# A change to a kernel

A Trainium2 kernel in raw Bass for eight cores. Each change is traced through the code before it is run; then its result is given, and at the end why.

## The inputs

From the reference program:

~~~python
kernel_name = 'mk_recurrent_d1_jaxref_1024_73f9ab'
def setup_inputs(seed: int = 0):
    np.random.seed(seed)
    _w = jnp.asarray
    def _L0_attn_setup():
        import jax, jax.numpy as jnp
        import numpy as np
        BS, L, D, N = (4, 2048, 1024, 16)
        key = jax.random.key(seed)
        ks = jax.random.split(key, 8)
        s = 1.0 / np.sqrt(D)
        x = jax.random.normal(ks[0], (BS, L, D), dtype=jnp.float32)
        W1 = jax.random.uniform(ks[1], (D, D), jnp.float32, -s, s)
        b1 = jax.random.uniform(ks[2], (D,), jnp.float32, -s, s)
        W2 = jax.random.uniform(ks[3], (D, N), jnp.float32, -s, s)
        b2 = jax.random.uniform(ks[4], (N,), jnp.float32, -s, s)
        W3 = jax.random.uniform(ks[5], (D, N), jnp.float32, -s, s)
        b3 = jax.random.uniform(ks[6], (N,), jnp.float32, -s, s)
        A = jax.random.normal(ks[7], (D, N), jnp.float32) * np.sqrt(2.0 / (D + N))
        return {'x': x, 'W1': W1, 'b1': b1, 'W2': W2, 'b2': b2, 'W3': W3, 'b3': b3, 'A': A}
    _L0_attn_in = _L0_attn_setup()
    def _L0_ffn_setup():
        import jax, jax.numpy as jnp
        import numpy as np
        IN_FEATURES = 1024
        ACT_BITS = 4
        def _hadamard(size: int) -> np.ndarray:
            h = np.array([[1.0]], dtype=np.float64)
            while h.shape[0] < size:
                h = np.block([[h, h], [h, -h]])
            return (h / np.sqrt(size)).astype(np.float32)
        def _quantize_activations(x, bits=ACT_BITS):
            pos = 2 ** (bits - 1) - 1
            neg = 2 ** (bits - 1)
            scale = jnp.clip(jnp.max(jnp.abs(jax.lax.stop_gradient(x)), axis=-1, keepdims=True), 1e-05) / pos
            q = jnp.clip(jnp.round(x / scale), -neg, pos) * scale
            return x + jax.lax.stop_gradient(q - x)
        def _ternary_quantize_ste(w):
            scale = jnp.clip(jnp.mean(jnp.abs(jax.lax.stop_gradient(w)), axis=1, keepdims=True), 1e-05)
            n = w / scale
            tern = jnp.where(n > 0.5, 1.0, jnp.where(n < -0.5, -1.0, 0.0))
            q = tern * scale
            return w + jax.lax.stop_gradient(q - w)
        key = jax.random.key(seed)
        k1, k2 = jax.random.split(key)
        x = jax.random.normal(k1, (8, 8192, IN_FEATURES), dtype=jnp.float32)
        bound = 1.0 / np.sqrt(IN_FEATURES)
        weight = jax.random.uniform(k2, (1024, IN_FEATURES), dtype=jnp.float32, minval=-bound, maxval=bound)
        return {'x': x, 'weight': weight}
    _L0_ffn_in = _L0_ffn_setup()
    _d = {
        "L0_attn_x": _L0_attn_in["x"],
        "L0_attn_W1": _L0_attn_in["W1"],
        "L0_attn_b1": _L0_attn_in["b1"],
        "L0_attn_W2": _L0_attn_in["W2"],
        "L0_attn_b2": _L0_attn_in["b2"],
        "L0_attn_W3": _L0_attn_in["W3"],
        "L0_attn_b3": _L0_attn_in["b3"],
        "L0_attn_A": _L0_attn_in["A"],
        "L0_ffn_weight": _L0_ffn_in["weight"],
    }
    _x0 = _d["L0_attn_x"]
    _d["L0_attn_x"] = jax.random.normal(jax.random.fold_in(jax.random.key(seed), 1), (2, 16384, 1024), dtype=_x0.dtype)
    del _x0
    return _d
~~~

## The kernel

This version passes the check below.

~~~python
import numpy as np
import ml_dtypes
from contextlib import ExitStack
import concourse.bass as bass
import concourse.mybir as mybir
from concourse.bass_utils import run_bass_kernel_spmd
F32 = mybir.dt.float32
BF16 = mybir.dt.bfloat16
F16 = mybir.dt.float16
AF = mybir.ActivationFunctionType
ALU = mybir.AluOpType
AX = mybir.AxisListType
NCORES = 8
DM = 1024
TPC = 32768 // NCORES
NT = TPC // 128
KC = 8
F = 4
LAG = 3
NX = 14
NXN = F + 3
NXT = F + 2
NQT = F + LAG + 1
NQD = 5
NP = 4
NS = 8
D_TAIL = NT - 2
T0 = 4
GROUPS = ((0, 1, 2), (3, 4, 5), (6, 7))
def _hadamard256_packed():
    h = np.array([[1.0]], dtype=np.float64)
    while h.shape[0] < 256:
        h = np.block([[h, h], [h, -h]])
    h = (h / 32.0).astype(np.float32)
    packed = h.reshape(2, 128, 256).transpose(1, 0, 2).reshape(128, 512)
    return np.ascontiguousarray(np.concatenate([packed, np.eye(128)], axis=1)).astype(np.float16)
def build_nc(nt=NT):
    nc = bass.Bass("TRN2", target_bir_lowering=False)
    x_hbm = nc.dram_tensor("x", [nt * 128, DM], F32, kind="ExternalInput").ap()
    w1_hbm = nc.dram_tensor("w1", [DM, DM], F32, kind="ExternalInput").ap()
    w23_hbm = nc.dram_tensor("w23", [DM, 32], F32, kind="ExternalInput").ap()
    b1_hbm = nc.dram_tensor("b1r", [1, DM], F32, kind="ExternalInput").ap()
    b23_hbm = nc.dram_tensor("b23r", [1, 32], F32, kind="ExternalInput").ap()
    wf_hbm = nc.dram_tensor("wf", [DM, DM], F32, kind="ExternalInput").ap()
    h_hbm = nc.dram_tensor("hpk", [128, 640], F16, kind="ExternalInput").ap()
    out_hbm = nc.dram_tensor("out", [nt * 128, DM], F32, kind="ExternalOutput").ap()
    with ExitStack() as es:
        S = lambda n, sh, dt: es.enter_context(nc.sbuf_tensor(n, sh, dt))
        SEM = lambda n: es.enter_context(nc.semaphore(n))
        W1c = [S(f"W1c{i}", [128, DM], BF16) for i in range(KC)]
        ternT = S("ternT", [128, KC * DM], BF16)
        Hs = S("Hs", [128, 640], F16)
        W23s = S("W23s", [128, KC * 32], BF16)
        w1r = S("w1r", [128, DM], BF16)
        w23r = S("w23r", [128, 32], BF16)
        c160 = S("c160", [128, 1], F32)
        ceps = S("ceps", [128, 1], F32)
        tgt = [S(f"tgt{i}", [128, DM], BF16) for i in range(2)]
        tlt = [S(f"tlt{i}", [128, DM], BF16) for i in range(2)]
        absum = [S(f"absum{i}", [128, 1], F32) for i in range(KC)]
        sw = [S(f"sw{i}", [128, 1], F32) for i in range(KC)]
        nsw = [S(f"nsw{i}", [128, 1], F32) for i in range(KC)]
        swh = [S(f"swh{i}", [128, 1], F32) for i in range(KC)]
        nswh = [S(f"nswh{i}", [128, 1], F32) for i in range(KC)]
        xb = [S(f"xb{i}", [128, DM], F32) for i in range(NX)]
        st6 = [S(f"st6_{i}", [128, 12], F32) for i in range(2)]
        mv = [S(f"mv{i}", [128, 2], F32) for i in range(4)]
        lnv = [S(f"lnv{i}", [128, 1], F32) for i in range(2)]
        rs = [S(f"rs{i}", [128, 1], F32) for i in range(4)]
        nm = [S(f"nm{i}", [128, 1], F32) for i in range(4)]
        xn = [S(f"xn{i}", [128, DM], F16) for i in range(NXN)]
        xnT = [S(f"xnT{i}", [128, DM], F16) for i in range(NXT)]
        uv = S("uv", [128, DM], F16)
        wq = [S(f"wq{i}", [128, DM], F16) for i in range(2)]
        mx = S("mx", [128, 1], F32)
        nsa = [S(f"nsa{i}", [128, 1], F32) for i in range(NS)]
        ninv = [S(f"ninv{i}", [128, 1], F32) for i in range(2)]
        cw = S("cw", [128, 16], F32)
        bc = S("bc", [128, 16], F32)
        dot = [S(f"dot{i}", [128, 1], F32) for i in range(2)]
        ncc = [S(f"ncc{i}", [128, 1], F32) for i in range(NS)]
        xqm = [S(f"xqm{i}", [128, DM], BF16) for i in range(2)]
        xqb = [S(f"xqb{i}", [128, DM], BF16) for i in range(2)]
        xqT = [S(f"xqT{i}", [128, DM], BF16) for i in range(NQT)]
        ez = S("ez", [128, DM], F32)
        delta = [S(f"delta{i}", [128, DM], F16) for i in range(2)]
        qd = [S(f"qd{i}", [128, DM], F16) for i in range(NQD)]
        eo = S("eo", [128, DM], F32)
        lo = S("lo", [128, DM], F32)
        sg = [S(f"sg{i}", [128, DM], F16) for i in range(2)]
        p = [S(f"p{i}", [128, DM], F32) for i in range(NP)]
        wfst = [p[0], p[1], p[2], p[3], eo, lo, xb[NX - 2], xb[NX - 1]]
        psZ = es.enter_context(nc.psum_tensor("psZ", [128, DM], F32))
        psH = es.enter_context(nc.psum_tensor("psH", [128, DM], F32))
        psO = [es.enter_context(nc.psum_tensor(f"psO{i}", [128, DM], F32)) for i in range(2)]
        sHS = SEM("sHS"); sW23 = SEM("sW23"); sB1 = SEM("sB1"); sB23 = SEM("sB23"); sR1 = SEM("sR1"); sR23 = SEM("sR23")
        sW1 = [SEM(f"sW1_{i}") for i in range(KC)]
        sWF = [SEM(f"sWF_{i}") for i in range(KC)]
        sX = [SEM(f"sX_{i}") for i in range(NX)]
        sXNT = [SEM(f"sXNT_{i}") for i in range(NXT)]
        sXQT = [SEM(f"sXQT_{i}") for i in range(NQT)]
        sST = [SEM(f"sST_{i}") for i in range(NP)]
        sSE = [SEM(f"sSE_{i}") for i in range(nt - D_TAIL)]
        pZ = SEM("pZ"); pO = SEM("pO"); pB = SEM("pB"); pH = SEM("pH"); pT = SEM("pT"); pX = SEM("pX")
        aXN = SEM("aXN"); aLV = SEM("aLV"); aRS = SEM("aRS"); aEZ = SEM("aEZ"); aLZ = SEM("aLZ")
        aRD = SEM("aRD"); aEO = SEM("aEO"); aLO = SEM("aLO"); aSG = SEM("aSG"); aAB = SEM("aAB"); aTE = SEM("aTE"); aXT = SEM("aXT")
        vK = SEM("vK"); vSR1 = SEM("vSR1"); vSR23 = SEM("vSR23"); vON = SEM("vON"); vCW = SEM("vCW"); vDOT = SEM("vDOT"); vU = SEM("vU"); vW = SEM("vW"); vP = SEM("vP")
        vQ = SEM("vQ"); vQS = SEM("vQS"); vMX = SEM("vMX"); vNS = SEM("vNS"); vNI = SEM("vNI"); vNC = SEM("vNC")
        vST = SEM("vST"); vMV = SEM("vMV"); vNM = SEM("vNM"); vSH = SEM("vSH"); vD = SEM("vD")
        vSW = SEM("vSW"); vSWH = SEM("vSWH"); vTG = SEM("vTG")
        gD = SEM("gD")
        W23s3 = W23s[:].rearrange("p (c n) -> p c n", c=KC)
        ternT3 = ternT[:].rearrange("p (c n) -> p c n", c=KC)
        T3 = lambda b: b[:].rearrange("p (c n) -> p c n", c=KC)
        def wait_xnt(eng, t):
            if t < T0:
                eng.wait_ge(aXT, t + 1)
            else:
                eng.wait_ge(sXNT[t % NXT], 16 * len([u for u in range(T0, t + 1) if u % NXT == t % NXT]))
        block = es.enter_context(nc.Block())
        @block.sync
        def _(sp):
            for c in range(-F - 5, nt):
                t = c + F - 1
                if 0 <= t < nt:
                    sp.wait_ge(vSH, t + 1)
                    if t >= NQT:
                        sp.wait_ge(pO, t - NQT + 1)
                    sp.dma_start(out=T3(xqT[t % NQT]), in_=T3(xqb[t % 2]),
                                 transpose=True).then_inc(sXQT[t % NQT], 16)
                t = c + F + 1
                if T0 <= t < nt:
                    sp.wait_ge(aXN, t + 1)
                    if t >= NXT:
                        sp.wait_ge(pZ, t - NXT + 1)
                    sp.dma_start(out=T3(xnT[t % NXT]), in_=T3(xn[t % NXN]),
                                 transpose=True).then_inc(sXNT[t % NXT], 16)
                t = c + F + 5
                if 0 <= t < nt:
                    if t >= NX:
                        sp.wait_ge(gD, t - NX + 1)
                    elif t >= NX - 2:
                        sp.wait_ge(vTG, 2 * KC)
                    sp.dma_start(out=xb[t % NX][:], in_=x_hbm[t * 128:(t + 1) * 128, :]).then_inc(sX[t % NX], 16)
                    if t == 0:
                        sp.dma_start(out=Hs[:], in_=h_hbm[:]).then_inc(sHS, 16)
            for t in range(D_TAIL, nt):
                sp.wait_ge(vD, t - D_TAIL + 1)
                sp.dma_start(out=out_hbm[t * 128:(t + 1) * 128, :],
                             in_=p[t % NP][:]).then_inc(sSE[t - D_TAIL], 16)
            for s in sSE:
                sp.wait_ge(s, 16)
        @block.tensor
        def _(pe):
            def z1(t):
                xT = xnT[t % NXT]
                wait_xnt(pe, t)
                if t == 0:
                    pe.wait_ge(vDOT, 1)
                    for ic in range(KC):
                        if ic == 0:
                            pe.wait_ge(sB1, 16)
                        else:
                            pe.wait_ge(vSR1, ic + 1)
                        for h in range(2):
                            last = pe.matmul(psZ[:, h * 512:(h + 1) * 512], xT[:, ic * 128:(ic + 1) * 128],
                                             W1c[ic][:, h * 512:(h + 1) * 512], start=(ic == 0), stop=(ic == KC - 1))
                    last.then_inc(pZ, 1)
                    return
                for h in range(2):
                    if h == 1:
                        pe.wait_ge(vDOT, t + 1)
                    for ic in range(KC):
                        last = pe.matmul(psZ[:, h * 512:(h + 1) * 512], xT[:, ic * 128:(ic + 1) * 128],
                                         W1c[ic][:, h * 512:(h + 1) * 512], start=(ic == 0), stop=(ic == KC - 1))
                last.then_inc(pZ, 1)
            def o3(t, h):
                o = psO[t % 2]
                if h == 0:
                    if t == 0:
                        pe.wait_ge(aTE, KC)
                    pe.wait_ge(sXQT[t % NQT], 16 * (t // NQT + 1))
                    if t >= 2:
                        pe.wait_ge(vP, t - 1)
                for ic in range(KC):
                    last = pe.matmul(o[:, h * 512:(h + 1) * 512], xqT[t % NQT][:, ic * 128:(ic + 1) * 128],
                                     ternT[:, ic * DM + h * 512:ic * DM + (h + 1) * 512],
                                     start=(ic == 0), stop=(ic == KC - 1))
                if h == 1:
                    last.then_inc(pO, 1)
            def bcm(t):
                wait_xnt(pe, t)
                pe.wait_ge(vON, t + 1)
                if t == 0:
                    pe.wait_ge(sB23, 16)
                else:
                    pe.wait_ge(aEZ, t)
                for ic in range(KC):
                    last = pe.matmul(psZ[:, 512:544], xnT[t % NXT][:, ic * 128:(ic + 1) * 128],
                                     W23s[:, ic * 32:(ic + 1) * 32], start=(ic == 0), stop=(ic == KC - 1))
                last.then_inc(pB, 1)
            def xh(t):
                pe.wait_ge(vW, t + 1)
                if t >= 1:
                    pe.wait_ge(aRD, t)
                for a in range(4):
                    for k in range(2):
                        last = pe.matmul(psH[:, a * 256:(a + 1) * 256],
                                         wq[t % 2][:, (2 * a + k) * 128:(2 * a + k + 1) * 128],
                                         Hs[:, k * 256:(k + 1) * 256], start=(k == 0), stop=(k == 1))
                last.then_inc(pH, 1)
            def turn(oc):
                pe.wait_ge(vTG, 2 * oc + 2)
                if oc >= 2:
                    pe.wait_ge(aTE, oc - 1)
                elif oc == 0:
                    pe.wait_ge(aXT, T0)
                for ic in range(KC):
                    sl = slice(ic * 128, (ic + 1) * 128)
                    pe.matmul(psO[oc % 2][:, sl], tgt[oc % 2][:, sl], Hs[:, 512:640], start=True, stop=False)
                    last = pe.matmul(psO[oc % 2][:, sl], tlt[oc % 2][:, sl], Hs[:, 512:640], start=False, stop=True)
                last.then_inc(pT, 1)
            def turn_x(t):
                pe.wait_ge(aXN, t + 1)
                if t == 0:
                    pe.wait_ge(sHS, 16)
                if t >= 2:
                    pe.wait_ge(aXT, t - 1)
                for ic in range(KC):
                    sl = slice(ic * 128, (ic + 1) * 128)
                    last = pe.matmul(psO[t % 2][:, sl], xn[t % NXN][:, sl], Hs[:, 512:640], start=True, stop=True)
                last.then_inc(pX, 1)
            for c in range(-F - 1, nt + LAG):
                if 0 <= c + F + 1 < T0:
                    turn_x(c + F + 1)
                if 0 <= c < nt:
                    z1(c)
                if 0 <= c - LAG < nt:
                    o3(c - LAG, 0)
                if 0 <= c + 1 < nt:
                    bcm(c + 1)
                if 0 <= c - LAG < nt:
                    o3(c - LAG, 1)
                if 0 <= c + F < nt:
                    xh(c + F)
                if 0 <= c < len(GROUPS):
                    for oc in GROUPS[c]:
                        turn(oc)
        @block.scalar
        def _(ac):
            ac.preload_act_table_set("natural_log_exp_and_others")
            for c in range(-F - 2, nt + LAG):
                t = c + F - 1
                if 0 <= t < nt:
                    ac.wait_ge(vNI, t + 1)
                    if t >= 2:
                        ac.wait_ge(vSH, t - 1)
                    ac.activation(xqm[t % 2][:], psH[:], AF.Identity, scale=ninv[t % 2][:],
                                  bias=c160[:]).then_inc(aRD, 1)
                t = c
                if 0 <= t < nt:
                    ac.wait_ge(pZ, t + 1)
                    ac.activation(ez[:], psZ[:], AF.Exp).then_inc(aEZ, 1)
                    ac.wait_ge(aEZ, t + 1)
                    if t >= 2:
                        ac.wait_ge(vQ, t - 1)
                    ac.activation(delta[t % 2][:], ez[:], AF.Ln, bias=1.0).then_inc(aLZ, 1)
                t = c + F + 1
                if 0 <= t < nt:
                    ac.wait_ge(vNM, t + 1)
                    if t >= NXN:
                        ac.wait_ge(vQ, t - NXN + 1)
                    ac.activation(xn[t % NXN][:], xb[t % NX][:], AF.Identity,
                                  bias=nm[t % 4][:], scale=rs[t % 4][:]).then_inc(aXN, 1)
                if 0 <= t < T0:
                    ac.wait_ge(pX, t + 1)
                    ac.activation(xnT[t % NXT][:], psO[t % 2][:], AF.Copy).then_inc(aXT, 1)
                t = c + F + 2
                if 0 <= t < nt:
                    if t == 0:
                        ac.wait_ge(vK, 2)
                    ac.wait_ge(vMV, t + 1)
                    ac.activation(lnv[t % 2][:], mv[t % 4][:, 1:2], AF.Ln, bias=ceps[:]).then_inc(aLV, 1)
                    ac.wait_ge(aLV, t + 1)
                    ac.activation(rs[t % 4][:], lnv[t % 2][:], AF.Exp, scale=-0.5).then_inc(aRS, 1)
                t = c - LAG
                if 0 <= t < nt:
                    ac.wait_ge(pO, t + 1)
                    ac.activation(eo[:], psO[t % 2][:], AF.Exp, scale=nsa[t % NS][:]).then_inc(aEO, 1)
                    ac.wait_ge(aEO, t + 1)
                    ac.activation(lo[:], eo[:], AF.Ln, bias=1.0).then_inc(aLO, 1)
                    ac.wait_ge(aLO, t + 1)
                    if t >= 2:
                        ac.wait_ge(vQS, t - 1)
                    ac.activation(sg[t % 2][:], lo[:], AF.Exp, scale=-1.0).then_inc(aSG, 1)
                if 0 <= c < len(GROUPS):
                    for oc in GROUPS[c]:
                        ac.wait_ge(sWF[oc], 16)
                        if oc >= 2:
                            ac.wait_ge(aAB, oc - 1)
                        ac.activation(sg[oc % 2][:], wfst[oc][:], AF.Abs, accum_out=absum[oc][:]).then_inc(aAB, 1)
                    for oc in GROUPS[c]:
                        ac.wait_ge(pT, oc + 1)
                        ac.activation(ternT3[:, :, oc * 128:(oc + 1) * 128], T3(psO[oc % 2]),
                                      AF.Copy).then_inc(aTE, 1)
        @block.vector
        def _(dv):
            dv.memset(c160[:], 160.0).then_inc(vK, 1)
            dv.memset(ceps[:], 1e-5).then_inc(vK, 1)
            def stats(t, half):
                if half == 0:
                    dv.wait_ge(sX[t % NX], 16 * (t // NX + 1))
                dv.bn_stats(st6[t % 2][:, 6 * half:6 * half + 6],
                            xb[t % NX][:, 512 * half:512 * half + 512]).then_inc(vST, 1)
            def aggr(t):
                dv.wait_ge(vST, 2 * t + 2)
                dv.bn_aggr(mv[t % 4][:], st6[t % 2][:]).then_inc(vMV, 1)
            def negmean(t):
                dv.wait_ge(aRS, t + 1)
                dv.tensor_scalar(nm[t % 4][:], mv[t % 4][:, 0:1], rs[t % 4][:], -1.0,
                                 ALU.mult, ALU.mult).then_inc(vNM, 1)
            def stage1(t):
                xT = xnT[t % NXT]
                wait_xnt(dv, t)
                dv.tensor_tensor(uv[:, 0:512], xT[:, 0:512], xT[:, 512:DM], ALU.add).then_inc(vU, 1)
                dv.tensor_tensor(uv[:, 512:DM], xT[:, 0:512], xT[:, 512:DM], ALU.subtract).then_inc(vU, 1)
            def stage2(t):
                u3 = uv[:].rearrange("p (a b n) -> p a b n", a=2, b=2)
                w3 = wq[t % 2][:].rearrange("p (a b n) -> p a b n", a=2, b=2)
                dv.wait_ge(vU, 2 * t + 2)
                if t >= 2:
                    dv.wait_ge(pH, t - 1)
                dv.tensor_tensor(w3[:, :, 0, :], u3[:, :, 0, :], u3[:, :, 1, :], ALU.add)
                dv.tensor_tensor(w3[:, :, 1, :], u3[:, :, 0, :], u3[:, :, 1, :], ALU.subtract).then_inc(vW, 1)
                dv.memset(xnT[t % NXT][0:1, 0:128], 1.0).then_inc(vON, 1)
            def less_row0(ic):
                if ic == 0:
                    dv.wait_ge(sR1, 16)
                dv.wait_ge(sW1[ic], 16)
                dv.tensor_tensor(W1c[ic][:], W1c[ic][:], w1r[:], ALU.subtract).then_inc(vSR1, 1)
            def prep(oc):
                w = wfst[oc]
                dv.wait_ge(aAB, oc + 1)
                dv.tensor_scalar(sw[oc][:], absum[oc][:], 1.0 / DM, 1e-5, ALU.mult, ALU.max).then_inc(vSW, 1)
                dv.wait_ge(vSW, oc + 1)
                dv.tensor_single_scalar(swh[oc][:], sw[oc][:], 0.5, ALU.mult).then_inc(vSWH, 1)
                dv.tensor_single_scalar(nswh[oc][:], sw[oc][:], -0.5, ALU.mult).then_inc(vSWH, 1)
                dv.tensor_single_scalar(nsw[oc][:], sw[oc][:], -1.0, ALU.mult).then_inc(vSWH, 1)
                dv.wait_ge(vSWH, 3 * oc + 3)
                if oc >= 2:
                    dv.wait_ge(pT, oc - 1)
                dv.tensor_scalar(tgt[oc % 2][:], w[:], swh[oc][:], sw[oc][:], ALU.is_gt, ALU.mult).then_inc(vTG, 1)
                dv.tensor_scalar(tlt[oc % 2][:], w[:], nswh[oc][:], nsw[oc][:], ALU.is_lt, ALU.mult).then_inc(vTG, 1)
            for c in range(-F - 3, nt + LAG + 1):
                t = c
                if 0 <= t < nt:
                    dv.wait_ge(pB, t + 1)
                    dv.tensor_copy(cw[:], psZ[:, 528:544]).then_inc(vCW, 1)
                    dv.wait_ge(vCW, t + 1)
                    dv.scalar_tensor_tensor(bc[:], psZ[:, 512:528], 1.0, cw[:], ALU.mult, ALU.mult,
                                            accum_out=dot[t % 2][:]).then_inc(vDOT, 1)
                t = c + F - 1
                if 0 <= t < nt:
                    dv.wait_ge(pH, t + 1)
                    dv.tensor_reduce(mx[:], psH[:], AX.X, ALU.max, apply_absolute_value=True).then_inc(vMX, 1)
                    dv.wait_ge(vMX, t + 1)
                    dv.tensor_scalar(nsa[t % NS][:], mx[:], 1e-5, -1.0 / 7.0, ALU.max, ALU.mult).then_inc(vNS, 1)
                    dv.wait_ge(vNS, t + 1)
                    dv.reciprocal(ninv[t % 2][:], nsa[t % NS][:]).then_inc(vNI, 1)
                t = c + F
                if 0 <= t < nt:
                    stage1(t)
                    stage2(t)
                t = c - 1
                if 0 <= t < nt:
                    dv.wait_ge(aLZ, t + 1)
                    dv.tensor_tensor(qd[t % NQD][:], xn[t % NXN][:], delta[t % 2][:], ALU.mult).then_inc(vQ, 1)
                t = c - 1 - LAG
                if 0 <= t < nt:
                    dv.wait_ge(aSG, t + 1)
                    dv.wait_ge(vQ, t + 1)
                    dv.tensor_tensor(qd[t % NQD][:], qd[t % NQD][:], sg[t % 2][:], ALU.mult).then_inc(vQS, 1)
                t = c + F - 1
                if 0 <= t < nt:
                    dv.wait_ge(aRD, t + 1)
                    if t >= 2:
                        dv.wait_ge(sXQT[(t - 2) % NQT], 16 * ((t - 2) // NQT + 1))
                    dv.tensor_scalar(xqb[t % 2][:], xqm[t % 2][:], -160.0, -1.0, ALU.add, ALU.mult).then_inc(vSH, 1)
                t = c - 1 - LAG
                if 0 <= t < nt:
                    dv.wait_ge(vQS, t + 1)
                    dv.wait_ge(vNC, t + 1)
                    if t >= NP:
                        dv.wait_ge(sST[t % NP], 16 * (t // NP))
                    dv.scalar_tensor_tensor(p[t % NP][:], psO[t % 2][:], ncc[t % NS][:], qd[t % NQD][:],
                                            ALU.mult, ALU.mult).then_inc(vP, 1)
                    if t >= D_TAIL:
                        dv.wait_ge(vP, t + 1)
                        dv.tensor_tensor(p[t % NP][:], xb[t % NX][:], p[t % NP][:], ALU.subtract).then_inc(vD, 1)
                t = c + F + 3
                if 0 <= t < nt:
                    stats(t, 0)
                    stats(t, 1)
                t = c
                if 0 <= t < nt:
                    dv.wait_ge(vDOT, t + 1)
                    dv.tensor_scalar(ncc[t % NS][:], dot[t % 2][:], nsa[t % NS][:], None,
                                     ALU.mult).then_inc(vNC, 1)
                if 0 <= c + F + 3 < nt:
                    aggr(c + F + 3)
                if 0 <= c + F + 2 < nt:
                    negmean(c + F + 2)
                if c == -3:
                    dv.wait_ge(sW23, 16)
                    dv.wait_ge(sR23, 16)
                    dv.tensor_tensor(W23s3, W23s3, w23r[:].unsqueeze(1).broadcast_to([128, KC, 32]),
                                     ALU.subtract).then_inc(vSR23, 1)
                    less_row0(0)
                if c == -2:
                    for ic in range(1, 4):
                        less_row0(ic)
                if c == -1:
                    for ic in range(4, KC):
                        less_row0(ic)
                if 0 <= c < len(GROUPS):
                    for oc in GROUPS[c]:
                        prep(oc)
        @block.gpsimd
        def _(g):
            g.dma_start(out=W23s3, in_=w23_hbm.rearrange("(c p) n -> p c n", p=128)).then_inc(sW23, 16)
            g.dma_start(out=w23r[:], in_=w23_hbm[0:1, :].broadcast_to([128, 32])).then_inc(sR23, 16)
            g.dma_start(out=w1r[:], in_=w1_hbm[0:1, :].broadcast_to([128, DM])).then_inc(sR1, 16)
            g.wait_ge(sX[1], 16)
            for ic in range(KC):
                g.dma_start(out=W1c[ic][:], in_=w1_hbm[ic * 128:(ic + 1) * 128, :]).then_inc(sW1[ic], 16)
            g.wait_ge(vSR23, 1)
            g.dma_start(out=W23s[0:1, 0:32], in_=b23_hbm[:]).then_inc(sB23, 16)
            g.wait_ge(vSR1, 1)
            g.dma_start(out=W1c[0][0:1, :], in_=b1_hbm[:]).then_inc(sB1, 16)
            for oc in range(KC):
                if oc >= 2:
                    g.wait_ge(pH, oc // 2 + 2)
                g.dma_start(out=wfst[oc][:], in_=wf_hbm[oc * 128:(oc + 1) * 128, :]).then_inc(sWF[oc], 16)
            for t in range(D_TAIL):
                g.wait_ge(vP, t + 1)
                g.tensor_tensor(p[t % NP][:], xb[t % NX][:], p[t % NP][:], ALU.subtract).then_inc(gD, 1)
                g.wait_ge(gD, t + 1)
                g.dma_start(out=out_hbm[t * 128:(t + 1) * 128, :], in_=p[t % NP][:]).then_inc(sST[t % NP], 16)
            for s in range(NP):
                g.wait_ge(sST[s], 16 * len(range(s, D_TAIL, NP)))
    return nc
_CACHE = {}
def kernel(L0_attn_x, L0_attn_W1, L0_attn_b1, L0_attn_W2, L0_attn_b2,
           L0_attn_W3, L0_attn_b3, L0_attn_A, L0_ffn_weight):
    del L0_attn_A
    x = np.ascontiguousarray(np.asarray(L0_attn_x, dtype=np.float32).reshape(32768, DM))
    W1 = np.ascontiguousarray(np.asarray(L0_attn_W1, dtype=np.float32))
    W23 = np.ascontiguousarray(np.concatenate(
        [np.asarray(L0_attn_W2, dtype=np.float32), np.asarray(L0_attn_W3, dtype=np.float32)], axis=1))
    b1r = np.ascontiguousarray(np.asarray(L0_attn_b1, dtype=np.float32).reshape(1, DM))
    b23r = np.ascontiguousarray(np.concatenate(
        [np.asarray(L0_attn_b2, dtype=np.float32), np.asarray(L0_attn_b3, dtype=np.float32)]).reshape(1, 32))
    wf = np.ascontiguousarray(np.asarray(L0_ffn_weight, dtype=np.float32))
    if "nc" not in _CACHE:
        _CACHE["nc"] = build_nc()
        _CACHE["hpk"] = _hadamard256_packed()
    nc = _CACHE["nc"]
    common = dict(w1=W1, w23=W23, b1r=b1r, b23r=b23r, wf=wf, hpk=_CACHE["hpk"])
    in_maps = [dict(common, x=np.ascontiguousarray(x[i * TPC:(i + 1) * TPC])) for i in range(NCORES)]
    res = run_bass_kernel_spmd(nc, in_maps, core_ids=list(range(NCORES)))
    out = np.concatenate([np.asarray(r["out"]) for r in res.results], axis=0)
    return out.reshape(2, 16384, DM)
~~~

## The check

Each version is built for the chip and then run in the instruction-level simulator with its race detector on. The run must end, and the outputs must be finite and agree with the reference within bounds. A version can fail by a data race, a semaphore race, a deadlock, NaN or inf, wrong values, a read of memory that it has not written, or a refusal by the build. The simulator fills memory that was never written with NaN and refuses most reads of bytes that still belong to an earlier tile. The race detector takes semaphore waits and drains, with what follows from them, as order. Queue order serves between TensorE's matmuls and transposes, except in the row-tile case below; on another engine it does not order a compute instruction's write after an earlier compute instruction's read, whatever the distance. It also counts as data races, when nothing orders them, two engines on one PSUM bank and 32-partition quadrant, reads included; two matmuls from different row tiles of one tiling mode into one bank and quadrant; and two Pool instructions in which different Q7 cores both read or both write the same 16 partitions, the cores being counted from each operand's start partition. A wait on an engine's compute instruction covers its earlier compute instructions. Most reads of SBUF or PSUM bytes last written under another tensor's name are refused, padding included.

## Change 1, to the kernel above

~~~diff
--- before.py
+++ after.py
@@ -15,18 +15,19 @@
 TPC = 32768 // NCORES
 NT = TPC // 128
 KC = 8
-F = 4
-LAG = 3
-NX = 14
+F = 3
+LAG = 2
+NX = 12
 NXN = F + 3
 NXT = F + 2
 NQT = F + LAG + 1
-NQD = 5
+NQD = 4
 NP = 4
 NS = 8
 D_TAIL = NT - 2
-T0 = 4
-GROUPS = ((0, 1, 2), (3, 4, 5), (6, 7))
+TX = 5
+TQ = 3
+GROUPS = ((0, 1, 2, 3), (4, 5, 6, 7))
 def _hadamard256_packed():
     h = np.array([[1.0]], dtype=np.float64)
     while h.shape[0] < 256:
@@ -57,11 +58,12 @@
         ceps = S("ceps", [128, 1], F32)
         tgt = [S(f"tgt{i}", [128, DM], BF16) for i in range(2)]
         tlt = [S(f"tlt{i}", [128, DM], BF16) for i in range(2)]
-        absum = [S(f"absum{i}", [128, 1], F32) for i in range(KC)]
-        sw = [S(f"sw{i}", [128, 1], F32) for i in range(KC)]
-        nsw = [S(f"nsw{i}", [128, 1], F32) for i in range(KC)]
-        swh = [S(f"swh{i}", [128, 1], F32) for i in range(KC)]
-        nswh = [S(f"nswh{i}", [128, 1], F32) for i in range(KC)]
+        absum = S("absum", [128, KC], F32)
+        sw = S("sw", [128, KC], F32)
+        nsw = S("nsw", [128, KC], F32)
+        swh = S("swh", [128, KC], F32)
+        nswh = S("nswh", [128, KC], F32)
+        wfx = [S(f"wfx{i}", [128, DM], F32) for i in range(2)]
         xb = [S(f"xb{i}", [128, DM], F32) for i in range(NX)]
         st6 = [S(f"st6_{i}", [128, 12], F32) for i in range(2)]
         mv = [S(f"mv{i}", [128, 2], F32) for i in range(4)]
@@ -89,7 +91,7 @@
         lo = S("lo", [128, DM], F32)
         sg = [S(f"sg{i}", [128, DM], F16) for i in range(2)]
         p = [S(f"p{i}", [128, DM], F32) for i in range(NP)]
-        wfst = [p[0], p[1], p[2], p[3], eo, lo, xb[NX - 2], xb[NX - 1]]
+        wfst = [p[0], p[1], p[2], p[3], eo, lo, wfx[0], wfx[1]]
         psZ = es.enter_context(nc.psum_tensor("psZ", [128, DM], F32))
         psH = es.enter_context(nc.psum_tensor("psH", [128, DM], F32))
         psO = [es.enter_context(nc.psum_tensor(f"psO{i}", [128, DM], F32)) for i in range(2)]
@@ -101,9 +103,9 @@
         sXQT = [SEM(f"sXQT_{i}") for i in range(NQT)]
         sST = [SEM(f"sST_{i}") for i in range(NP)]
         sSE = [SEM(f"sSE_{i}") for i in range(nt - D_TAIL)]
-        pZ = SEM("pZ"); pO = SEM("pO"); pB = SEM("pB"); pH = SEM("pH"); pT = SEM("pT"); pX = SEM("pX")
+        pZ = SEM("pZ"); pO = SEM("pO"); pB = SEM("pB"); pH = SEM("pH"); pT = SEM("pT"); pX = SEM("pX"); pQ = SEM("pQ")
         aXN = SEM("aXN"); aLV = SEM("aLV"); aRS = SEM("aRS"); aEZ = SEM("aEZ"); aLZ = SEM("aLZ")
-        aRD = SEM("aRD"); aEO = SEM("aEO"); aLO = SEM("aLO"); aSG = SEM("aSG"); aAB = SEM("aAB"); aTE = SEM("aTE"); aXT = SEM("aXT")
+        aRD = SEM("aRD"); aEO = SEM("aEO"); aLO = SEM("aLO"); aSG = SEM("aSG"); aAB = SEM("aAB"); aTE = SEM("aTE"); aXT = SEM("aXT"); aQT = SEM("aQT")
         vK = SEM("vK"); vSR1 = SEM("vSR1"); vSR23 = SEM("vSR23"); vON = SEM("vON"); vCW = SEM("vCW"); vDOT = SEM("vDOT"); vU = SEM("vU"); vW = SEM("vW"); vP = SEM("vP")
         vQ = SEM("vQ"); vQS = SEM("vQS"); vMX = SEM("vMX"); vNS = SEM("vNS"); vNI = SEM("vNI"); vNC = SEM("vNC")
         vST = SEM("vST"); vMV = SEM("vMV"); vNM = SEM("vNM"); vSH = SEM("vSH"); vD = SEM("vD")
@@ -113,34 +115,39 @@
         ternT3 = ternT[:].rearrange("p (c n) -> p c n", c=KC)
         T3 = lambda b: b[:].rearrange("p (c n) -> p c n", c=KC)
         def wait_xnt(eng, t):
-            if t < T0:
+            if t < TX:
                 eng.wait_ge(aXT, t + 1)
             else:
-                eng.wait_ge(sXNT[t % NXT], 16 * len([u for u in range(T0, t + 1) if u % NXT == t % NXT]))
+                eng.wait_ge(sXNT[t % NXT], 16 * len([u for u in range(TX, t + 1) if u % NXT == t % NXT]))
+        def wait_xqt(eng, t):
+            if t < TQ:
+                eng.wait_ge(aQT, t + 1)
+            else:
+                eng.wait_ge(sXQT[t % NQT], 16 * len([u for u in range(TQ, t + 1) if u % NQT == t % NQT]))
         block = es.enter_context(nc.Block())
         @block.sync
         def _(sp):
             for c in range(-F - 5, nt):
+                t = c + F + 1
+                if TX <= t < nt:
+                    sp.wait_ge(aXN, t + 1)
+                    if t >= NXT:
+                        sp.wait_ge(pZ, t - NXT + 1)
+                    sp.dma_start(out=T3(xnT[t % NXT]), in_=T3(xn[t % NXN]),
+                                 transpose=True).then_inc(sXNT[t % NXT], 16)
                 t = c + F - 1
-                if 0 <= t < nt:
+                if TQ <= t < nt:
                     sp.wait_ge(vSH, t + 1)
                     if t >= NQT:
                         sp.wait_ge(pO, t - NQT + 1)
                     sp.dma_start(out=T3(xqT[t % NQT]), in_=T3(xqb[t % 2]),
                                  transpose=True).then_inc(sXQT[t % NQT], 16)
-                t = c + F + 1
-                if T0 <= t < nt:
-                    sp.wait_ge(aXN, t + 1)
-                    if t >= NXT:
-                        sp.wait_ge(pZ, t - NXT + 1)
-                    sp.dma_start(out=T3(xnT[t % NXT]), in_=T3(xn[t % NXN]),
-                                 transpose=True).then_inc(sXNT[t % NXT], 16)
                 t = c + F + 5
                 if 0 <= t < nt:
                     if t >= NX:
                         sp.wait_ge(gD, t - NX + 1)
-                    elif t >= NX - 2:
-                        sp.wait_ge(vTG, 2 * KC)
+                    elif 2 <= t < 8:
+                        sp.wait_ge(sX[t - 2], 16)
                     sp.dma_start(out=xb[t % NX][:], in_=x_hbm[t * 128:(t + 1) * 128, :]).then_inc(sX[t % NX], 16)
                     if t == 0:
                         sp.dma_start(out=Hs[:], in_=h_hbm[:]).then_inc(sHS, 16)
@@ -179,7 +186,7 @@
                 if h == 0:
                     if t == 0:
                         pe.wait_ge(aTE, KC)
-                    pe.wait_ge(sXQT[t % NQT], 16 * (t // NQT + 1))
+                    wait_xqt(pe, t)
                     if t >= 2:
                         pe.wait_ge(vP, t - 1)
                 for ic in range(KC):
@@ -214,7 +221,9 @@
                 if oc >= 2:
                     pe.wait_ge(aTE, oc - 1)
                 elif oc == 0:
-                    pe.wait_ge(aXT, T0)
+                    pe.wait_ge(aXT, TX)
+                else:
+                    pe.wait_ge(aQT, TQ)
                 for ic in range(KC):
                     sl = slice(ic * 128, (ic + 1) * 128)
                     pe.matmul(psO[oc % 2][:, sl], tgt[oc % 2][:, sl], Hs[:, 512:640], start=True, stop=False)
@@ -224,15 +233,21 @@
                 pe.wait_ge(aXN, t + 1)
                 if t == 0:
                     pe.wait_ge(sHS, 16)
-                if t >= 2:
-                    pe.wait_ge(aXT, t - 1)
+                else:
+                    pe.wait_ge(aXT, t)
                 for ic in range(KC):
                     sl = slice(ic * 128, (ic + 1) * 128)
-                    last = pe.matmul(psO[t % 2][:, sl], xn[t % NXN][:, sl], Hs[:, 512:640], start=True, stop=True)
+                    last = pe.matmul(psO[0][:, sl], xn[t % NXN][:, sl], Hs[:, 512:640], start=True, stop=True)
                 last.then_inc(pX, 1)
+            def turn_q(t):
+                pe.wait_ge(vSH, t + 1)
+                if t >= 1:
+                    pe.wait_ge(aQT, t)
+                for ic in range(KC):
+                    sl = slice(ic * 128, (ic + 1) * 128)
+                    last = pe.matmul(psO[1][:, sl], xqb[t % 2][:, sl], Hs[:, 512:640], start=True, stop=True)
+                last.then_inc(pQ, 1)
             for c in range(-F - 1, nt + LAG):
-                if 0 <= c + F + 1 < T0:
-                    turn_x(c + F + 1)
                 if 0 <= c < nt:
                     z1(c)
                 if 0 <= c - LAG < nt:
@@ -241,15 +256,30 @@
                     bcm(c + 1)
                 if 0 <= c - LAG < nt:
                     o3(c - LAG, 1)
+                if 0 <= c + F + 1 < TX:
+                    turn_x(c + F + 1)
                 if 0 <= c + F < nt:
                     xh(c + F)
+                if 0 <= c + F - 1 < TQ:
+                    turn_q(c + F - 1)
                 if 0 <= c < len(GROUPS):
                     for oc in GROUPS[c]:
                         turn(oc)
         @block.scalar
         def _(ac):
             ac.preload_act_table_set("natural_log_exp_and_others")
+            def normal(t):
+                ac.wait_ge(vNM, t + 1)
+                if t >= NXN:
+                    ac.wait_ge(vQ, t - NXN + 1)
+                ac.activation(xn[t % NXN][:], xb[t % NX][:], AF.Identity,
+                              bias=nm[t % 4][:], scale=rs[t % 4][:]).then_inc(aXN, 1)
+                if t < TX:
+                    ac.wait_ge(pX, t + 1)
+                    ac.activation(xnT[t % NXT][:], psO[0][:], AF.Copy).then_inc(aXT, 1)
             for c in range(-F - 2, nt + LAG):
+                if 0 <= c + F + 1 < nt and c < 0:
+                    normal(c + F + 1)
                 t = c + F - 1
                 if 0 <= t < nt:
                     ac.wait_ge(vNI, t + 1)
@@ -261,20 +291,14 @@
                 if 0 <= t < nt:
                     ac.wait_ge(pZ, t + 1)
                     ac.activation(ez[:], psZ[:], AF.Exp).then_inc(aEZ, 1)
+                if 0 <= c + F + 1 < nt and c >= 0:
+                    normal(c + F + 1)
+                t = c
+                if 0 <= t < nt:
                     ac.wait_ge(aEZ, t + 1)
                     if t >= 2:
                         ac.wait_ge(vQ, t - 1)
                     ac.activation(delta[t % 2][:], ez[:], AF.Ln, bias=1.0).then_inc(aLZ, 1)
-                t = c + F + 1
-                if 0 <= t < nt:
-                    ac.wait_ge(vNM, t + 1)
-                    if t >= NXN:
-                        ac.wait_ge(vQ, t - NXN + 1)
-                    ac.activation(xn[t % NXN][:], xb[t % NX][:], AF.Identity,
-                                  bias=nm[t % 4][:], scale=rs[t % 4][:]).then_inc(aXN, 1)
-                if 0 <= t < T0:
-                    ac.wait_ge(pX, t + 1)
-                    ac.activation(xnT[t % NXT][:], psO[t % 2][:], AF.Copy).then_inc(aXT, 1)
                 t = c + F + 2
                 if 0 <= t < nt:
                     if t == 0:
@@ -283,6 +307,10 @@
                     ac.activation(lnv[t % 2][:], mv[t % 4][:, 1:2], AF.Ln, bias=ceps[:]).then_inc(aLV, 1)
                     ac.wait_ge(aLV, t + 1)
                     ac.activation(rs[t % 4][:], lnv[t % 2][:], AF.Exp, scale=-0.5).then_inc(aRS, 1)
+                t = c + F - 1
+                if 0 <= t < TQ:
+                    ac.wait_ge(pQ, t + 1)
+                    ac.activation(xqT[t % NQT][:], psO[1][:], AF.Copy).then_inc(aQT, 1)
                 t = c - LAG
                 if 0 <= t < nt:
                     ac.wait_ge(pO, t + 1)
@@ -298,7 +326,7 @@
                         ac.wait_ge(sWF[oc], 16)
                         if oc >= 2:
                             ac.wait_ge(aAB, oc - 1)
-                        ac.activation(sg[oc % 2][:], wfst[oc][:], AF.Abs, accum_out=absum[oc][:]).then_inc(aAB, 1)
+                        ac.activation(sg[oc % 2][:], wfst[oc][:], AF.Abs, accum_out=absum[:, oc:oc + 1]).then_inc(aAB, 1)
                     for oc in GROUPS[c]:
                         ac.wait_ge(pT, oc + 1)
                         ac.activation(ternT3[:, :, oc * 128:(oc + 1) * 128], T3(psO[oc % 2]),
@@ -338,19 +366,22 @@
                     dv.wait_ge(sR1, 16)
                 dv.wait_ge(sW1[ic], 16)
                 dv.tensor_tensor(W1c[ic][:], W1c[ic][:], w1r[:], ALU.subtract).then_inc(vSR1, 1)
+            def scales(g, a, b):
+                dv.wait_ge(aAB, b)
+                dv.tensor_scalar(sw[:, a:b], absum[:, a:b], 1.0 / DM, 1e-5, ALU.mult, ALU.max).then_inc(vSW, 1)
+                dv.wait_ge(vSW, g + 1)
+                dv.tensor_single_scalar(swh[:, a:b], sw[:, a:b], 0.5, ALU.mult).then_inc(vSWH, 1)
+                dv.tensor_single_scalar(nswh[:, a:b], sw[:, a:b], -0.5, ALU.mult).then_inc(vSWH, 1)
+                dv.tensor_single_scalar(nsw[:, a:b], sw[:, a:b], -1.0, ALU.mult).then_inc(vSWH, 1)
+                dv.wait_ge(vSWH, 3 * g + 3)
             def prep(oc):
                 w = wfst[oc]
-                dv.wait_ge(aAB, oc + 1)
-                dv.tensor_scalar(sw[oc][:], absum[oc][:], 1.0 / DM, 1e-5, ALU.mult, ALU.max).then_inc(vSW, 1)
-                dv.wait_ge(vSW, oc + 1)
-                dv.tensor_single_scalar(swh[oc][:], sw[oc][:], 0.5, ALU.mult).then_inc(vSWH, 1)
-                dv.tensor_single_scalar(nswh[oc][:], sw[oc][:], -0.5, ALU.mult).then_inc(vSWH, 1)
-                dv.tensor_single_scalar(nsw[oc][:], sw[oc][:], -1.0, ALU.mult).then_inc(vSWH, 1)
-                dv.wait_ge(vSWH, 3 * oc + 3)
                 if oc >= 2:
                     dv.wait_ge(pT, oc - 1)
-                dv.tensor_scalar(tgt[oc % 2][:], w[:], swh[oc][:], sw[oc][:], ALU.is_gt, ALU.mult).then_inc(vTG, 1)
-                dv.tensor_scalar(tlt[oc % 2][:], w[:], nswh[oc][:], nsw[oc][:], ALU.is_lt, ALU.mult).then_inc(vTG, 1)
+                dv.tensor_scalar(tgt[oc % 2][:], w[:], swh[:, oc:oc + 1], sw[:, oc:oc + 1],
+                                 ALU.is_gt, ALU.mult).then_inc(vTG, 1)
+                dv.tensor_scalar(tlt[oc % 2][:], w[:], nswh[:, oc:oc + 1], nsw[:, oc:oc + 1],
+                                 ALU.is_lt, ALU.mult).then_inc(vTG, 1)
             for c in range(-F - 3, nt + LAG + 1):
                 t = c
                 if 0 <= t < nt:
@@ -383,8 +414,10 @@
                 t = c + F - 1
                 if 0 <= t < nt:
                     dv.wait_ge(aRD, t + 1)
-                    if t >= 2:
-                        dv.wait_ge(sXQT[(t - 2) % NQT], 16 * ((t - 2) // NQT + 1))
+                    if TQ <= t - 2:
+                        wait_xqt(dv, t - 2)
+                    elif t >= 2:
+                        dv.wait_ge(pQ, t - 1)
                     dv.tensor_scalar(xqb[t % 2][:], xqm[t % 2][:], -160.0, -1.0, ALU.add, ALU.mult).then_inc(vSH, 1)
                 t = c - 1 - LAG
                 if 0 <= t < nt:
@@ -410,19 +443,16 @@
                     aggr(c + F + 3)
                 if 0 <= c + F + 2 < nt:
                     negmean(c + F + 2)
-                if c == -3:
+                if c == -2:
                     dv.wait_ge(sW23, 16)
                     dv.wait_ge(sR23, 16)
                     dv.tensor_tensor(W23s3, W23s3, w23r[:].unsqueeze(1).broadcast_to([128, KC, 32]),
                                      ALU.subtract).then_inc(vSR23, 1)
-                    less_row0(0)
-                if c == -2:
-                    for ic in range(1, 4):
-                        less_row0(ic)
                 if c == -1:
-                    for ic in range(4, KC):
+                    for ic in range(KC):
                         less_row0(ic)
                 if 0 <= c < len(GROUPS):
+                    scales(c, GROUPS[c][0], GROUPS[c][-1] + 1)
                     for oc in GROUPS[c]:
                         prep(oc)
         @block.gpsimd
@@ -430,17 +460,14 @@
             g.dma_start(out=W23s3, in_=w23_hbm.rearrange("(c p) n -> p c n", p=128)).then_inc(sW23, 16)
             g.dma_start(out=w23r[:], in_=w23_hbm[0:1, :].broadcast_to([128, 32])).then_inc(sR23, 16)
             g.dma_start(out=w1r[:], in_=w1_hbm[0:1, :].broadcast_to([128, DM])).then_inc(sR1, 16)
-            g.wait_ge(sX[1], 16)
             for ic in range(KC):
                 g.dma_start(out=W1c[ic][:], in_=w1_hbm[ic * 128:(ic + 1) * 128, :]).then_inc(sW1[ic], 16)
+            for oc in range(KC):
+                g.dma_start(out=wfst[oc][:], in_=wf_hbm[oc * 128:(oc + 1) * 128, :]).then_inc(sWF[oc], 16)
             g.wait_ge(vSR23, 1)
             g.dma_start(out=W23s[0:1, 0:32], in_=b23_hbm[:]).then_inc(sB23, 16)
             g.wait_ge(vSR1, 1)
             g.dma_start(out=W1c[0][0:1, :], in_=b1_hbm[:]).then_inc(sB1, 16)
-            for oc in range(KC):
-                if oc >= 2:
-                    g.wait_ge(pH, oc // 2 + 2)
-                g.dma_start(out=wfst[oc][:], in_=wf_hbm[oc * 128:(oc + 1) * 128, :]).then_inc(sWF[oc], 16)
             for t in range(D_TAIL):
                 g.wait_ge(vP, t + 1)
                 g.tensor_tensor(p[t % NP][:], xb[t % NX][:], p[t % NP][:], ALU.subtract).then_inc(gD, 1)
~~~

### Trace

1. The diff in order.
 - Constants: F=3, LAG=2, NX=12, NQD=4, TX=5, TQ=3, two GROUPS of four. Derived: NXN=6, NXT=5, NQT=6.
 - absum, sw, nsw, swh, nswh become [128,8] tensors; wfx0/1 are new, and wfst[6], wfst[7] use them.
 - New semaphores pQ and aQT; new wait_xqt.
 - SP: the xnT transpose moves ahead of the xqT one, and loads 2..7 wait on sX[t-2].
 - PE: turn_x uses psO[0] only and moves after o3; turn_q uses psO[1]; turn(1) waits on aQT.
 - ACT: normal(t) moves; the xqT copy is added.
 - DVE: scales per group; the xqb wait is split; less_row0 moves.
 - Pool: the wf loads move before the bias loads and lose their pH waits; the sX[1] wait goes.

2. Space. Removed per partition: two xb (8192 B), one xn, one xnT, two xqT and one qd (2048 B each, 10240 B), and one psO-free nothing in PSUM. Added: wfx 8192 B. Forty small tensors become five. SBUF shrinks. PSUM stays 4 × 4 KiB = 16 KiB. Semaphores: sX −2, sXNT 6→5, sXQT 8→6, plus pQ and aQT: fewer in all.

3. Ring depths. xb 12: load t waits gD ≥ t−11, that is, tile t−12 subtracted. SP at c issues load c+8, needing gD of c−4; DVE makes vP for t=c'−3, so tile c−4 comes at DVE c'=c−1. DVE at c−1 needs stats(c+2), already loaded. No cycle. Stats at c' needs load c'+6, issued at SP c'−2. Last load t=31 needs gD 20; D_TAIL=30 suffices.
 xn 6: normal(t) waits vQ ≥ t−5, so qd of t−6 is done; PE and the DMA reads of xn t−6 precede it through aXT/sXNT → z1 → aLZ → vQ.
 xnT 5: DMA t waits pZ ≥ t−4, covering z1(t−5). DVE stage1 and the memset on t−5 came before, since bcm waits vON. The DVE memset to t−5 is therefore ordered too.

4. nsa and ncc have 8 slots, written at c+2 and read by ACT at t=c−2: a span of 4 to 5. The ACT read of nsa[t−8] by exp: DVE has waited aSG(t−8) long before. qd 4 slots: qd t is written at c=t+1 and read by p at c=t+3; qd t+4 is written at t+5. DVE reads of qd t then a DVE write of qd t+4: is the read of slot t by p ordered by a wait? p(t) increments vP; the next write at c=t+5 must follow a wait covering p(t). In between, at c=t+4, DVE waits vQS ≥ t+2, where vQS(t+1) was issued at c=t+4 after p(t) (issued c=t+3). A wait on an engine's compute instruction covers its earlier compute instructions, so p(t) is covered.

5. dot has 2 slots, mv 4, rs 4, nm 4. mv(t) written at aggr c=t−6; the slot's earlier reader negmean(t−4) ran at c=t−4−5=t−9, then vNM waits through ACT aXN. aggr waits vST of later DVE instructions, covering it. ACT read mv(t−4) for lnv before aRS, which negmean waited. rs(t) is written by ACT; its earlier DVE reader negmean(t−4) was waited by vNM(t−3) in normal. ACT's own read of rs(t−4) in normal, then write: at c=t−5 ACT writes rs(t), waiting aLV(t), issued after normal(t−4) at c=t−8. Covered. nm(t) by DVE needs ACT normal(t−4) finished: negmean(t) waits aRS(t), later on ACT. Covered. st6 two slots: stats(t) overwrites st6 of t−2, read by aggr(t−2); aggr(t−1) waited vST(2t), stats(t−1) half 1, issued after aggr(t−2). Covered.

6. Startup order for deadlock. ACT c=−4: normal(0) waits vNM(1), then pX(1). But rs(0) comes from t=c+F+2=0 at c=−5, so it precedes. DVE negmean(0) at c=−5, after aggr(0) at c=−6. PE at c=−4: turn_x(0), xh needs c+3≥0, none. At c=−3: PE turn_x(1), xh(0). xh(0) needs vW(1): DVE stage1(0) at c=−3 needs aXT(1). PE xh(0) before turn_q: c+2=−1, none. ACT c=−3 normal(1) needs vNM(2), DVE c=−4: fine. At c=−2: PE turn_x(2), xh(1), turn_q(0). ACT c=−2: normal(2), xqm(0) needing vNI(1) from DVE c=−2, itself needing pH(1); then the copy waits pQ(1). turn_q(0) waits vSH(1), on DVE c=−2 after stage1(1), aRD(1). xh(1) waits vW(2) from DVE c=−2 and aRD(1): both made before. DVE W23 subtraction at c=−2 and all less_row0 at c=−1 wait only for DMAs.

7. PE c=−1: bcm(0), turn_x(3), xh(2), turn_q(1). bcm(0) waits vON(1), made at DVE c=−3, and sB23, needing vSR23 from DVE c=−2. That DVE reaches the end of c=−2 needs stats(4), aggr, negmean(3) ← aRS(4), ACT c=−2 before the xqT copy: fine. Pool's wf loads have no wait ahead. ACT c=−1 normal(3) waits pX(4), after bcm(0): fine. PE c=0: z1(0), waits vDOT(1), sB1; sB1 needs vSR1 from DVE c=−1, whose preceding work needs ACT c=−1 (aRD(2), aRS). ACT c=−1 needs turn_x(3), before z1(0). No cycle.

8. c=0 continued. PE: z1(0), bcm(1) needs aEZ(1) and vON(2); turn_x(4) needs aXN(5); xh(3); turn_q(2); turns 0..3. ACT c=0: xqm(2) needs vNI(3) from DVE c=0, needing pH(3) from PE c=−1; exp(0); normal(4) waits pX(5), after bcm(1). Then delta, rs(5), copy pQ(3), then Abs and tern copies. DVE c=0: dot(0), mx(2), stage1(3) needs aXT(4), xqb(2): t−2=0, waits pQ(1). scales waits aAB(4). prep(0), prep(1), prep(2) waits pT(1), prep(3). turn(0) waits aXT 5, turn(2) waits aTE(1): ACT issues Abs 0..3 first. Fine.

9. psO banks. psO[0]: turn_x(t) waits aXT(t), turn(0) waits all five; psO[1] likewise with aQT. At c=1 turn(4) waits aTE(3). o3(0) at c=2 waits aTE 8; p(0) reads psO[0] at DVE c=3. No two engines overlap.

10. xqT: slots 0..2 are ACT-written; TQ=3 starts DMA on slot 3. Slot 0's first DMA is t=6, semaphore count 16 for u=6. DMA waits pO ≥ 1, covering o3(0). sXNT: t=5 goes to slot 0, waits pZ ≥1. wait_xnt counts: u=5 → 16, u=10 → 32.

11. Are SP waits circular? At SP c=1: xnT 5 needs aXN(6)? ACT normal(5) at c=1 supplies it, and it waits vNM(6) from DVE c=0. Then xqT 3 needs vSH(4) from DVE c=1, whose stage1(4) needs only aXT(5). Middle trip c=10: SP issues xnT 14 (aXN 15, pZ 10), xqT 12 (vSH 13, pO 7), load 18 (gD 7). ACT normal(14) waits vQ 9, made at DVE c=9 after delta(8). Each supplier belongs to this or an earlier trip. Both transpose kinds stay on the SP queue; of two transposes in flight together, the Trainium skill warns only of those from different streams.

12. Does moving normal between exp and delta lose an order? exp(t) overwrites ez, read by delta(t−1). After delta(t−1) ACT waits aLV(t+4), issued later; past c=26 the aEO wait takes over. Covered to c=31. uv in the tail, where aggr stops at c=25: the vCW wait at each DVE trip's start covers stage2 before stage1 rewrites uv.

13. The lost pH and vTG waits. wf loads write p, eo, lo and wfx as their first contents, so nothing precedes them. First reuse: eo at ACT c=2 waits pO(1), behind aTE 8, pT 8 and vTG 16, so prep's reads are done; p[0] is later still. scales(0) waits aAB 4, scales(1) aAB 8; vSW reaches 1 and 2, vSWH 3 and 6. All eight columns are written before being read.

14. Values. turn_q multiplies xqb (BF16) by the F16 identity, as a regular matmul with F32 output, giving xqb chunks transposed exactly; the copy writes T3 layout. Row-0 ones land after stage1's reads (vU wait), before bcm (vON). xqb slot reuse: t=2,3,4 wait pQ 1,2,3, t=5 waits sXQT of 3.

15. Weighing: no fault found. The riskiest access is the shared use of psO by turn_x, turn_q and turn, closed by `pe.wait_ge(aXT, TX)` and `pe.wait_ge(aQT, TQ)`; next is the shortened qd ring, closed by the vQS wait. The forecast is a pass.

Verdict before the run: it passes the check (chance of passing: 86 in 100).

### Result

The version passed the check.

## Why change 1 passed

A near version deadlocked:

~~~text
DeadlockException: Deadlock detected!
simulate(): machine quiescent with 5 timeline(s) still parked — deadlock:
  Core 0: PE waits for ACT, ACT waits for PE.
  Core 0: PE is stuck at I-377 (EventSemaphore, just before kernel.py:240): aXN (Sem158) is 4 and must be >= 5. ACT I-2385 (Activation, kernel.py:275) would add 1, but comes 3 instructions after I-2382, where ACT is stuck; 27 more instructions would add to it.
  Core 0: ACT is stuck at I-2382 (EventSemaphore, just before kernel.py:293): pZ (Sem151) is 0 and must be >= 1. PE I-412 (Matmult, kernel.py:173) would add 1, but comes 35 instructions after I-377, where PE is stuck; 31 more instructions would add to it.
[cut]
~~~

From that version to this one:

~~~diff
--- before.py
+++ after.py
@@ -249,6 +249,4 @@
                 last.then_inc(pQ, 1)
             for c in range(-F - 1, nt + LAG):
-                if 0 <= c + F + 1 < TX:
-                    turn_x(c + F + 1)
                 if 0 <= c < nt:
                     z1(c)
@@ -259,4 +257,6 @@
                 if 0 <= c - LAG < nt:
                     o3(c - LAG, 1)
+                if 0 <= c + F + 1 < TX:
+                    turn_x(c + F + 1)
                 if 0 <= c + F < nt:
                     xh(c + F)
~~~

The place most easily broken is trip c = 0, where the change puts `normal(4)` after the exp of tile 0: `if 0 <= c + F + 1 < nt and c >= 0:` follows `ac.wait_ge(pZ, t + 1)` on ACT. So aXN reaches 5 only once z1(0) has raised pZ. On PE, `turn_x(4)` waits `pe.wait_ge(aXN, t + 1)`, that is 5, and falls in the same trip c = 0.

In this version turn_x stands after z1, bcm and o3. PE therefore issues z1(0), pZ reaches 1, ACT runs the exp and then normal(4), and turn_x(4) goes through. bcm(1), also ahead of turn_x(4), needs aEZ 1, which the exp gives before normal(4).

The near version called turn_x first in the trip. Its message shows exactly that ring: PE stuck with aXN 4 of 5, ACT stuck with pZ 0 of 1, and the Matmult that raises pZ lying 35 instructions behind PE's wait. For c < 0 no z1 runs and normal comes first on ACT, so tiles 0 to 3 pass in either order. The rule comes from the code and the message: each engine takes its own waits in program order.

On a chip. No chip run of this version is shown, and a pass in the simulator leaves that open.

The trace in hindsight. The forecast was right. Step 8 decided it: it places z1(0) and bcm(1) before turn_x(4) on PE, and exp(0) before normal(4) on ACT, which is the order whose reverse hung. Step 15 names psO sharing as riskiest and leaves this order out, though that is a ranking. False in step 4: "nsa and ncc have 8 slots, written at c+2 and read by ACT at t=c−2" holds for nsa only; DVE writes ncc for t=c and reads it itself in p for t=c−3, a span of 3, so eight slots still suffice. Wrong in step 3: "DVE at c−1 needs stats(c+2)" names too early a tile, since `stats(t, 0)` runs for t = c' + 6, which at c' = c−1 is tile c+5; SP issued that load at c−3, so there is still no cycle.

To carry over. When a producer is moved behind a wait on one engine, check that its consumer on the other engine is issued after the instruction that satisfies that wait, in the first trip where both conditions hold.
